# A change to a kernel

A Trainium2 kernel in Tile. Each change is traced through the code before it is run; then its result is given, and at the end why.

## The inputs

From the reference program:

~~~python
kernel_name = 'mk_xattn_ffn_d2_seqx_r8_22d154'
~~~

The reference program's inputs, by name, type and shape:

~~~text
x: float32 [32, 56, 256]
ctx_2048: float32 [32, 1500, 256]
mask_BxS2_bk0: bool [32, 1500]
L0_xattn_decay: float32 []
L0_xattn_W_in: float32 [256, 256]
L0_xattn_b_in: float32 [256]
L0_xattn_W_out: float32 [256, 256]
L0_xattn_b_out: float32 [256]
L0_xattn_gamma: float32 [256]
L0_xattn_beta: float32 [256]
L0_ffn_gate_w: float32 [16, 256]
L0_ffn_w_gate: float32 [16, 176, 256]
L0_ffn_w_up: float32 [16, 176, 256]
L0_ffn_w_down: float32 [16, 256, 176]
L1_ffn_gate_w: float32 [2, 256]
L1_ffn_w_gate: float32 [2, 1024, 256]
L1_ffn_w_up: float32 [2, 1024, 256]
L1_ffn_w_down: float32 [2, 256, 1024]
~~~

## The kernel

This version passes the check below.

~~~python
from contextlib import ExitStack
import concourse.bass as bass
import concourse.tile as tile
from concourse import mybir
from concourse.masks import make_identity
from concourse._compat import with_exitstack
F32 = mybir.dt.float32
U8 = mybir.dt.uint8
AF = mybir.ActivationFunctionType
ALU = mybir.AluOpType
AX = mybir.AxisListType
PSUM = bass.MemoryType.PSUM
DRAM = bass.MemoryType.DRAM
P = 128
B, S, D, T = 32, 56, 256, 1500
KD = D // P
NP = B // 2
GP = 4
NG = NP // GP
TOK = 2 * S
GT = GP * TOK
TA = 11
TM = P * TA
TR = T - TM
NCH = TA + 1
E0, F0, K0 = 16, 176, 6
NF0 = E0 * F0 // P
E1, F1 = 2, 1024
NF1 = E1 * F1 // P
EPS = 1e-5
BIG = 1e30
ISC = 1.0 / 16.0
@with_exitstack
def xattn_ffn_kernel(
    ctx: ExitStack,
    tc: tile.TileContext,
    x: bass.AP,
    cx: bass.AP,
    mask: bass.AP,
    decay: bass.AP,
    w_in: bass.AP,
    b_in: bass.AP,
    w_out: bass.AP,
    b_out: bass.AP,
    gamma: bass.AP,
    beta: bass.AP,
    gw0: bass.AP,
    wg0: bass.AP,
    wu0: bass.AP,
    wd0: bass.AP,
    gw1: bass.AP,
    wg1: bass.AP,
    wu1: bass.AP,
    wd1: bass.AP,
    out: bass.AP,
):
    nc = tc.nc
    V, A, PE, G = nc.vector, nc.scalar, nc.tensor, nc.gpsimd
    const = ctx.enter_context(tc.tile_pool(name="const", bufs=1))
    small = ctx.enter_context(tc.tile_pool(name="small", bufs=3))
    rows = ctx.enter_context(tc.tile_pool(name="rows", bufs=2))
    cpool = ctx.enter_context(tc.tile_pool(name="ctx", bufs=4))
    dram = ctx.enter_context(tc.tile_pool(name="scratch", bufs=1, space=DRAM))
    ident = const.tile([P, P], F32, name="ident")
    make_identity(nc, ident)
    flip = const.tile([P, P], F32, name="flip")
    G.memset(flip, 0.0)
    G.affine_select(
        out=flip, in_=flip, compare_op=ALU.not_equal, fill=1.0,
        base=-(P - 1), pattern=[[1, P]], channel_multiplier=1,
    )
    ones = const.tile([P, P], F32, name="ones")
    G.memset(ones, 1.0)
    eps = const.tile([P, 1], F32, name="eps")
    G.memset(eps, EPS)
    xr = const.tile([P, NP, D], F32, name="xr")
    G.memset(xr, 0.0)
    gw0_sb = const.tile([P, KD, E0], F32, name="gw0_sb")
    gw1_sb = const.tile([P, KD, E1], F32, name="gw1_sb")
    xnp = const.tile([P, KD, NP * P], F32, name="xnp")
    def load_ctx(b):
        c = cpool.tile([P, NCH, D], F32, tag="ctx", name=f"ctx{b}")
        nc.sync.dma_start(
            out=c[:, 0:TA, :], in_=cx[b, 0:TM, :].rearrange("(p j) d -> p j d", j=TA)
        )
        nc.sync.dma_start(out=c[0:TR, TA, :], in_=cx[b, TM:T, :])
        return c
    def chunk(j):
        return P if j < TA else TR
    def norm_scales(src, n):
        st = small.tile([P, GP, 6], F32, tag="st", name="st")
        mv = small.tile([P, GP, 2], F32, tag="mv", name="mv")
        rs = small.tile([P, GP], F32, tag="rs", name="rs")
        for q in range(n):
            V.bn_stats(out=st[:, q, :], in_=src[:, q, :])
            V.bn_aggr(out=mv[:, q, :], in_=st[:, q, :])
        A.activation(rs[:, :n], mv[:, :n, 1], AF.Sqrt, bias=eps)
        V.reciprocal(rs[:, :n], rs[:, :n])
        return mv, rs
    def norm(dst, src, n):
        mv, rs = norm_scales(src, n)
        for q in range(n):
            V.tensor_scalar(
                dst[:, q, :], src[:, q, :], mv[:, q, 0:1], rs[:, q : q + 1],
                ALU.subtract, ALU.mult,
            )
    with tc.tile_pool(name="w0", bufs=1) as w0p:
        wg0_sb = w0p.tile([P, KD, E0 * F0], F32, name="wg0_sb")
        wu0_sb = w0p.tile([P, KD, E0 * F0], F32, name="wu0_sb")
        wd0_sb = w0p.tile([P, NF0, D], F32, name="wd0_sb")
        with tc.tile_pool(name="p1", bufs=1) as p1, tc.tile_pool(
            name="p1_ps", bufs=2, space=PSUM
        ) as ps, tc.tile_pool(name="p1_acc", bufs=1, space=PSUM) as psa:
            kd = p1.tile([1, 4], F32, name="kd")
            nc.sync.dma_start(out=kd[:, 0:1], in_=decay)
            V.scalar_tensor_tensor(
                kd[:, 1:2], kd[:, 0:1], -1.0, kd[:, 0:1], ALU.mult, ALU.min
            )
            A.activation(kd[:, 1:2], kd[:, 1:2], AF.Exp)
            V.tensor_scalar(kd[:, 2:3], kd[:, 1:2], 1.0, None, ALU.add)
            V.reciprocal(kd[:, 2:3], kd[:, 2:3])
            V.tensor_scalar(kd[:, 3:4], kd[:, 0:1], 0.0, kd[:, 1:2], ALU.is_ge, ALU.max)
            V.tensor_tensor(kd[:, 3:4], kd[:, 3:4], kd[:, 2:3], ALU.mult)
            crow = p1.tile([1, T], F32, name="crow")
            V.tensor_tensor_scan(
                crow, kd[:, 3:4].to_broadcast([1, T]), ones[0:1, 0:1].to_broadcast([1, T]), 0.0,
                ALU.mult, ALU.add,
            )
            ccol = p1.tile([P, NCH], F32, name="ccol")
            xv = x.rearrange("(p h) s d -> h s p d", h=2)
            for h in range(2):
                nc.scalar.dma_start(out=xr[64 * h : 64 * h + S, :, :], in_=xv[h])
            nc.scalar.dma_start(out=gw0_sb, in_=gw0)
            nc.scalar.dma_start(out=gw1_sb, in_=gw1)
            win_sb = p1.tile([P, KD, D], F32, name="win_sb")
            wout_sb = p1.tile([P, KD, D], F32, name="wout_sb")
            bin_sb = p1.tile([P, KD], F32, name="bin_sb")
            bout_sb = p1.tile([1, D], F32, name="bout_sb")
            gam = p1.tile([P, D], F32, name="gam")
            bet = p1.tile([P, D], F32, name="bet")
            nc.scalar.dma_start(out=win_sb, in_=w_in)
            nc.scalar.dma_start(out=wout_sb, in_=w_out)
            nc.scalar.dma_start(out=bin_sb, in_=b_in)
            nc.scalar.dma_start(out=bout_sb, in_=b_out)
            nc.scalar.dma_start(out=gam, in_=gamma.partition_broadcast(P))
            nc.scalar.dma_start(out=bet, in_=beta.partition_broadcast(P))
            cz = p1.tile([P, NCH, 2 * B - 1], F32, name="cz")
            G.memset(cz, 0.0)
            cr = ps.tile([P, 512], F32, tag="ps", name="cr")
            crv = crow[:, TR:T].rearrange("o (p j) -> o j p", j=TA)
            for j in range(TA):
                PE.matmul(
                    cr[:, j : j + 1], lhsT=crv[:, j, :], rhs=ones[0:1, 0:1], start=True, stop=True
                )
            PE.matmul(
                cr[0:TR, TA : TA + 1], lhsT=crow[:, 0:TR], rhs=ones[0:1, 0:1],
                start=True, stop=True,
            )
            V.tensor_copy(ccol[:, 0:TA], cr[:, 0:TA])
            V.tensor_copy(ccol[0:TR, TA : TA + 1], cr[0:TR, TA : TA + 1])
            cf = ps.tile([P, 512], F32, tag="ps", name="cf")
            PE.matmul(cf[:, 0:TA], lhsT=flip, rhs=ccol[:, 0:TA], start=True, stop=True)
            for j in range(TA):
                V.tensor_copy(cz[:, j, B - 1 : B], cf[:, TA - 1 - j : TA - j])
            cg = ps.tile([P, 512], F32, tag="ps", name="cg")
            PE.matmul(
                cg[0:TR, 0:1], lhsT=flip[0:TR, P - TR : P], rhs=ccol[0:TR, TA : TA + 1],
                start=True, stop=True,
            )
            V.tensor_copy(cz[0:TR, TA, B - 1 : B], cg[0:TR, 0:1])
            acc = psa.tile([P, D], F32, name="acc")
            ncq = NCH // 4
            w0_after = {12: (wg0_sb, wg0), 18: (wu0_sb, wu0), 24: (wd0_sb, wd0)}
            for b in range(B):
                c = load_ctx(b)
                if b in w0_after:
                    sb, w = w0_after[b]
                    nc.sync.dma_start(out=sb, in_=w)
                for m in range(ncq):
                    for g in range(4):
                        j = 4 * m + g
                        r = chunk(j)
                        PE.matmul(
                            acc[32 * g : 32 * g + 32, :],
                            lhsT=cz[0:r, j, B - 1 - b : 2 * B - 1 - b],
                            rhs=c[0:r, j, :],
                            start=(b == 0 and m == 0),
                            stop=(b == B - 1 and m == ncq - 1),
                        )
            xn0 = p1.tile([P, NP, D], F32, name="xn0")
            for g in range(NG):
                gs = slice(GP * g, GP * g + GP)
                norm(xn0[:, gs, :], xr[:, gs, :], GP)
                for p in range(GP * g, GP * g + GP):
                    G.tensor_tensor(xr[:, p, :], xr[:, p, :], bet, ALU.add)
            sel4 = p1.tile([P, B], F32, name="sel4")
            V.tensor_reduce(sel4, ident.rearrange("p (g b) -> p b g", b=B), AX.X, ALU.add)
            selb = p1.tile([B, B, 64], F32, name="selb")
            V.tensor_copy(selb, ident[0:B, 0:B].unsqueeze(2).to_broadcast([B, B, 64]))
            selbf = selb.rearrange("q b s -> q (b s)")
            cs = p1.tile([P, 1], F32, name="cs")
            V.tensor_reduce(cs, cz[:, :, B - 1], AX.X, ALU.add)
            cp = ps.tile([P, 512], F32, tag="ps", name="cp")
            PE.matmul(cp[:, 0:1], lhsT=ones, rhs=cs, start=True, stop=True)
            call = p1.tile([P, 1], F32, name="call")
            V.tensor_copy(call, cp[:, 0:1])
            bcol = p1.tile([P, KD], F32, name="bcol")
            V.tensor_scalar(bcol, bin_sb, call, 1.0 / T, ALU.mult, ALU.mult)
            acc_sb = p1.tile([P, D], F32, name="acc_sb")
            V.tensor_copy(acc_sb, acc)
            sp = ps.tile([P, 512], F32, tag="ps", name="sp")
            for k in range(KD):
                PE.matmul(
                    sp[:, k * B : (k + 1) * B], lhsT=acc_sb[:, k * P : (k + 1) * P], rhs=sel4,
                    start=True, stop=True,
                )
            s_sb = p1.tile([P, KD, B], F32, name="s_sb")
            V.tensor_copy(s_sb.rearrange("p k b -> p (k b)"), sp[:, 0 : KD * B])
            hp = ps.tile([P, 512], F32, tag="ps", name="hp")
            h_sb = p1.tile([P, KD, B], F32, name="h_sb")
            for e in range(KD):
                for k in range(KD):
                    PE.matmul(
                        hp[:, e * B : (e + 1) * B],
                        lhsT=win_sb[:, k, e * P : (e + 1) * P], rhs=s_sb[:, k, :],
                        start=(k == 0), stop=(k == KD - 1),
                    )
            for e in range(KD):
                V.tensor_scalar(
                    h_sb[:, e, :], hp[:, e * B : (e + 1) * B], 1.0 / T, bcol[:, e : e + 1],
                    ALU.mult, ALU.add,
                )
            mp = ps.tile([P, 512], F32, tag="ps", name="mp")
            for k in range(KD):
                PE.matmul(
                    mp[0:B, 0:D], lhsT=h_sb[:, k, :], rhs=wout_sb[:, k, :],
                    start=(k == 0), stop=False,
                )
            PE.matmul(mp[0:B, 0:D], lhsT=ones[0:1, 0:B], rhs=bout_sb, start=False, stop=True)
            m_sb = p1.tile([B, D], F32, name="m_sb")
            V.tensor_copy(m_sb, mp[0:B, 0:D])
            for g in range(NG):
                gs = slice(GP * g, GP * g + GP)
                for p in range(GP * g, GP * g + GP):
                    bp = ps.tile([P, 512], F32, tag="ps", name="bp")
                    PE.matmul(
                        bp[:, 0:D], lhsT=selbf[:, p * P : (p + 1) * P], rhs=m_sb,
                        start=True, stop=True,
                    )
                    V.tensor_tensor(xn0[:, p, :], xn0[:, p, :], bp[:, 0:D], ALU.add)
                norm(xn0[:, gs, :], xn0[:, gs, :], GP)
                for p in range(GP * g, GP * g + GP):
                    G.tensor_tensor(xn0[:, p, :], xn0[:, p, :], gam, ALU.mult)
                    V.tensor_tensor(xr[:, p, :], xr[:, p, :], xn0[:, p, :], ALU.add)
        ctxs = {b: load_ctx(b) for b in range(4)}
        def normed_rows(g):
            xn = rows.tile([P, GP, D], F32, tag="xn", name="xn")
            norm(xn, xr[:, GP * g : GP * g + GP, :], GP)
            return xn
        def experts(g, pools, nf, ne, xnT, wg, wu, wd, weight):
            wk, pgu, py = pools
            ys = [py.tile([P, GT], F32, tag=f"y{k}", name=f"y{k}") for k in range(KD)]
            hs = {}
            for i in range(nf + 1):
                if i < nf:
                    gp = pgu.tile([P, GT], F32, tag="gp", name="gp")
                    up = pgu.tile([P, GT], F32, tag="up", name="up")
                    for w, o in ((wg, gp), (wu, up)):
                        for k in range(KD):
                            PE.matmul(
                                o, lhsT=w[:, k, i * P : (i + 1) * P], rhs=xnT[:, k, :],
                                start=(k == 0), stop=(k == KD - 1),
                            )
                    sg = wk.tile([P, GT], F32, tag="sg", name="sg")
                    A.activation(sg, gp, AF.Silu)
                    V.tensor_tensor(sg, sg, up, ALU.mult)
                    hh = wk.tile([P, GT], F32, tag="hh", name="hh")
                    V.tensor_tensor(hh, sg, weight(i), ALU.mult)
                    hs[i] = hh
                if i > 0:
                    hh = hs.pop(i - 1)
                    for k in range(KD):
                        PE.matmul(
                            ys[k], lhsT=wd[:, i - 1, k * P : (k + 1) * P], rhs=hh,
                            start=(i == 1), stop=(i == nf),
                        )
            return ys
        def add_back(g, ys, yT, pm):
            for k in range(KD):
                A.copy(
                    yT[:, k, :].rearrange("p (b s) -> p b s", s=64)[:, :, 0:S],
                    ys[k].rearrange("p (b s) -> p b s", s=S),
                )
            for q in range(GP):
                tp = pm.tile([P, 512], F32, tag="pm", name="tp")
                for k in range(KD):
                    PE.transpose(
                        tp[:, k * P : (k + 1) * P], yT[:, k, q * P : (q + 1) * P], ident
                    )
                p = GP * g + q
                V.tensor_tensor(xr[:, p, :], xr[:, p, :], tp[:, 0:D], ALU.add)
        def group_T(wk, pm, xn):
            xnT = wk.tile([P, KD, GT], F32, tag="xnT", name="xnT")
            for q in range(GP):
                tp = pm.tile([P, 512], F32, tag="pm", name="tp")
                for k in range(KD):
                    PE.transpose(
                        tp[:, k * P : (k + 1) * P], xn[:, q, k * P : (k + 1) * P], ident
                    )
                for k in range(KD):
                    V.tensor_copy(
                        xnT[:, k, q * TOK : (q + 1) * TOK].rearrange("p (h s) -> p h s", s=S),
                        tp[:, k * P : (k + 1) * P].rearrange("p (h s) -> p h s", s=64)[:, :, 0:S],
                    )
            return xnT
        def gate_probs(pm, xnT, gw, ne):
            lp = pm.tile([P, 512], F32, tag="pm", name="lp")
            for q in range(GP):
                for k in range(KD):
                    PE.matmul(
                        lp[0:TOK, q * ne : (q + 1) * ne],
                        lhsT=xnT[:, k, q * TOK : (q + 1) * TOK], rhs=gw[:, k, :],
                        start=(k == 0), stop=(k == KD - 1),
                    )
            lv = lp[0:TOK, 0 : GP * ne].rearrange("p (q e) -> p q e", e=ne)
            mx = small.tile([TOK, GP], F32, tag="mx", name="mx")
            V.tensor_reduce(mx, lv, AX.X, ALU.max)
            pr = small.tile([TOK, GP, ne + 2], F32, tag=f"pr{ne}", name="pr")
            V.memset(pr[:, :, ne : ne + 2], -1.0)
            pv = pr[:, :, 0:ne]
            V.tensor_tensor(pv, lv, mx.unsqueeze(2).to_broadcast([TOK, GP, ne]), ALU.subtract)
            A.activation(pv, pv, AF.Exp)
            V.tensor_reduce(mx, pv, AX.X, ALU.add)
            V.reciprocal(mx, mx)
            V.tensor_tensor(pv, pv, mx.unsqueeze(2).to_broadcast([TOK, GP, ne]), ALU.mult)
            return pr
        def spread(g, pm, wk, cw, ne):
            tp = pm.tile([P, 512], F32, tag="pm", name="tp")
            for q in range(GP):
                PE.transpose(tp[0:ne, q * TOK : (q + 1) * TOK], cw[:, q, :], ident[0:TOK, 0:TOK])
            cT = wk.tile([ne, GT], F32, tag="cT", name="cT")
            V.tensor_copy(cT, tp[0:ne, 0:GT])
            cd = dram.tile([ne, GT], F32, tag=f"cw{ne}_{g}", name=f"cw{ne}_{g}")
            nc.sync.dma_start(out=cd, in_=cT)
            return cd
        with tc.tile_pool(name="f0", bufs=2) as wk, tc.tile_pool(
            name="f0y", bufs=1
        ) as yp, tc.tile_pool(name="f0c", bufs=6) as cwp, tc.tile_pool(
            name="f0_gu", bufs=2, space=PSUM
        ) as pgu, tc.tile_pool(name="f0_y", bufs=1, space=PSUM) as py, tc.tile_pool(
            name="f0_m", bufs=2, space=PSUM
        ) as pm:
            yT = yp.tile([P, KD, GP * P], F32, name="yT")
            G.memset(yT, 0.0)
            def route0(g):
                xnT = group_T(wk, pm, normed_rows(g))
                pr = gate_probs(pm, xnT, gw0_sb, E0)
                m8 = small.tile([TOK, GP, 8], F32, tag="m8", name="m8")
                rp = small.tile([TOK, GP, E0 + 2], F32, tag="rp", name="rp")
                for q in range(GP):
                    V.max(out=m8[:, q, :], in_=pr[:, q, 0:E0])
                V.memset(m8[:, :, K0:8], -1.0)
                for q in range(GP):
                    V.match_replace(
                        out=rp[:, q, :], in_to_replace=m8[:, q, :], in_values=pr[:, q, :],
                        imm_value=0.0,
                    )
                cw = small.tile([TOK, GP, E0], F32, tag="cw0", name="cw")
                V.tensor_tensor(cw, pr[:, :, 0:E0], rp[:, :, 0:E0], ALU.subtract)
                return xnT, spread(g, pm, wk, cw, E0)
            def weight0(cd):
                def one(i):
                    t = cwp.tile([P, GT], F32, tag="cwb", name="cwb")
                    r = 0
                    while r < P:
                        e = (i * P + r) // F0
                        n = min(P, (e + 1) * F0 - i * P) - r
                        nc.sync.dma_start(
                            out=t[r : r + n, :], in_=cd[e, :].partition_broadcast(n)
                        )
                        r += n
                    return t
                return one
            routed = route0(0)
            for g in range(NG):
                ahead = route0(g + 1) if g + 1 < NG else None
                xnT, cd = routed
                ys = experts(
                    g, (wk, pgu, py), NF0, E0, xnT, wg0_sb, wu0_sb, wd0_sb, weight0(cd)
                )
                add_back(g, ys, yT, pm)
                xn = normed_rows(g)
                for q in range(GP):
                    tp = pm.tile([P, 512], F32, tag="pm", name="tp")
                    for k in range(KD):
                        PE.transpose(
                            tp[:, k * P : (k + 1) * P], xn[:, q, k * P : (k + 1) * P], ident
                        )
                    p = GP * g + q
                    A.copy(
                        xnp[:, :, p * P : (p + 1) * P],
                        tp[:, 0:D].rearrange("p (k c) -> p k c", c=P),
                    )
                routed = ahead
    w1p = ctx.enter_context(tc.tile_pool(name="w1", bufs=1))
    wg1_sb = w1p.tile([P, KD, E1 * F1], F32, name="wg1_sb")
    wu1_sb = w1p.tile([P, KD, E1 * F1], F32, name="wu1_sb")
    wd1_sb = w1p.tile([P, NF1, D], F32, name="wd1_sb")
    for sb, w in ((wg1_sb, wg1), (wu1_sb, wu1), (wd1_sb, wd1)):
        nc.gpsimd.dma_start(out=sb, in_=w)
    widths = [512, 512, T - 1024]
    with tc.tile_pool(name="at", bufs=1) as at, tc.tile_pool(
        name="ctxT", bufs=3
    ) as ctp, tc.tile_pool(name="at2", bufs=2) as at2, tc.tile_pool(
        name="at_tr", bufs=2, space=PSUM
    ) as ptr, tc.tile_pool(name="at_sc", bufs=3, space=PSUM) as psc, tc.tile_pool(
        name="at_pt", bufs=2, space=PSUM
    ) as ppt, tc.tile_pool(name="at_o", bufs=1, space=PSUM) as po:
        def transposed(b):
            c = ctxs[b]
            cT = ctp.tile([P, KD, T], F32, tag="cT", name="cT")
            for k in range(KD):
                for n in range(3):
                    tp = ptr.tile([P, 512], F32, tag="tr", name="tp")
                    for jj in range(4):
                        r = chunk(4 * n + jj)
                        PE.transpose(
                            tp[:, jj * P : jj * P + r],
                            c[0:r, 4 * n + jj, k * P : (k + 1) * P],
                            ident[0:r, 0:r],
                        )
                    dst = cT[:, k, 512 * n : 512 * n + widths[n]]
                    if n == 1:
                        V.tensor_copy(dst, tp[:, 0 : widths[n]])
                    else:
                        A.copy(dst, tp[:, 0 : widths[n]])
            return cT
        def mask_terms(p):
            mu = at.tile([P, T], U8, tag="mu", name="mu")
            for h in range(2):
                nc.sync.dma_start(
                    out=mu[64 * h : 64 * h + 64, :], in_=mask[2 * p + h, :].partition_broadcast(64)
                )
            mf = at2.tile([P, T], F32, tag="mf", name="mf")
            G.tensor_scalar(
                mf[:, 0:TM].rearrange("q (j p) -> q j p", p=P),
                mu[:, 0:TM].rearrange("q (p j) -> q j p", j=TA),
                -1.0, BIG, ALU.add, ALU.mult,
            )
            G.tensor_scalar(mf[:, TM:T], mu[:, TM:T], -1.0, BIG, ALU.add, ALU.mult)
            return mf
        def scores(p, cTs, mf):
            sc = at2.tile([P, T], F32, tag="sc", name="sc")
            mx3 = small.tile([P, 4], F32, tag="mx3", name="mx3")
            for n in range(3):
                w = widths[n]
                cols = slice(512 * n, 512 * n + w)
                sp = psc.tile([P, 512], F32, tag="sp", name="sp")
                for k in range(KD):
                    for h in range(2):
                        PE.matmul(
                            sp[64 * h : 64 * h + 64, 0:w],
                            lhsT=xnp[:, k, p * P + 64 * h : p * P + 64 * h + 64],
                            rhs=cTs[h][:, k, cols],
                            start=(k == 0), stop=(k == KD - 1),
                        )
                V.tensor_tensor_reduce(
                    out=sc[:, cols], in0=sp[:, 0:w], in1=mf[:, cols], scale=1.0,
                    scalar=-3.0e38, op0=ALU.add, op1=ALU.max, accum_out=mx3[:, n : n + 1],
                )
            V.tensor_reduce(mx3[:, 3:4], mx3[:, 0:3], AX.X, ALU.max)
            return sc, mx3
        def attend(p, sc, mx3):
            nb = small.tile([P, 3], F32, tag="nb", name="nb")
            V.tensor_scalar(nb[:, 0:1], mx3[:, 3:4], -ISC, None, ALU.mult)
            A.activation(sc, sc, AF.Exp, bias=nb[:, 0:1], scale=ISC, accum_out=nb[:, 1:2])
            V.reciprocal(nb[:, 1:2], nb[:, 1:2])
            V.tensor_scalar(nb[:, 2:3], mx3[:, 3:4], -0.5 * BIG, None, ALU.is_gt)
            V.tensor_tensor(nb[:, 2:3], nb[:, 2:3], nb[:, 1:2], ALU.mult)
            pT = at.tile([P, NCH, P], F32, tag="pT", name="pT")
            for n in range(3):
                tp = ppt.tile([P, 512], F32, tag="pt", name="tp")
                for jj in range(4):
                    j = 4 * n + jj
                    r = chunk(j)
                    PE.transpose(
                        tp[0:r, jj * P : (jj + 1) * P], sc[:, j * P : j * P + r], ident
                    )
                full = 4 if n < 2 else 3
                V.tensor_copy(
                    pT[:, 4 * n : 4 * n + full, :].rearrange("p j c -> p (j c)"),
                    tp[:, 0 : full * P],
                )
                if full < 4:
                    V.tensor_copy(pT[0:TR, TA, :], tp[0:TR, 3 * P : 4 * P])
            op = po.tile([P, D], F32, tag="op", name="op")
            for j in range(NCH):
                r = chunk(j)
                for h in range(2):
                    PE.matmul(
                        op[64 * h : 64 * h + 64, :],
                        lhsT=pT[0:r, j, 64 * h : 64 * h + 64],
                        rhs=ctxs[2 * p + h][0:r, j, :],
                        start=(j == 0), stop=(j == NCH - 1),
                    )
            V.scalar_tensor_tensor(
                xr[:, p, :], op, nb[:, 2:3], xr[:, p, :], ALU.mult, ALU.add
            )
        mf = mask_terms(0)
        cTs = [transposed(0), transposed(1)]
        for p in range(NP):
            sc, mx3 = scores(p, cTs, mf)
            if p + 1 < NP:
                mf = mask_terms(p + 1)
                cTs = [transposed(2 * p + 2), transposed(2 * p + 3)]
            attend(p, sc, mx3)
            for h in range(2):
                del ctxs[2 * p + h]
                if 2 * p + h + 4 < B:
                    ctxs[2 * p + h + 4] = load_ctx(2 * p + h + 4)
    ov = out.rearrange("(p h) s d -> h s p d", h=2)
    with tc.tile_pool(name="f1", bufs=2) as wk, tc.tile_pool(
        name="f1y", bufs=1
    ) as yp, tc.tile_pool(name="f1c", bufs=2) as cwp, tc.tile_pool(
        name="f1_gu", bufs=2, space=PSUM
    ) as pgu, tc.tile_pool(name="f1_y", bufs=1, space=PSUM) as py, tc.tile_pool(
        name="f1_m", bufs=2, space=PSUM
    ) as pm:
        yT = yp.tile([P, KD, GP * P], F32, name="yT1")
        G.memset(yT, 0.0)
        def route1(g):
            xnT = group_T(wk, pm, normed_rows(g))
            pr = gate_probs(pm, xnT, gw1_sb, E1)
            cw = small.tile([TOK, GP, E1], F32, tag="cw1", name="cw")
            V.tensor_tensor(cw[:, :, 0:1], pr[:, :, 0:1], pr[:, :, 1:2], ALU.is_ge)
            V.tensor_tensor(cw[:, :, 1:2], pr[:, :, 1:2], pr[:, :, 0:1], ALU.is_gt)
            V.tensor_tensor(cw, cw, pr[:, :, 0:E1], ALU.mult)
            cd = spread(g, pm, wk, cw, E1)
            ws = []
            for e in range(E1):
                t = cwp.tile([P, GT], F32, tag=f"cwb{e}", name=f"cwb{e}")
                nc.sync.dma_start(out=t, in_=cd[e, :].partition_broadcast(P))
                ws.append(t)
            return xnT, ws
        routed = route1(0)
        for g in range(NG):
            ahead = route1(g + 1) if g + 1 < NG else None
            xnT, ws = routed
            ys = experts(
                g, (wk, pgu, py), NF1, E1, xnT, wg1_sb, wu1_sb, wd1_sb,
                lambda i: ws[i // (F1 // P)],
            )
            add_back(g, ys, yT, pm)
            for h in range(2):
                nc.sync.dma_start(
                    out=ov[h][:, GP * g : GP * g + GP, :],
                    in_=xr[64 * h : 64 * h + S, GP * g : GP * g + GP, :],
                )
            routed = ahead
def _halves(w):
    return w.reshape(KD, P, -1).transpose(1, 0, 2)
def kernel(**inputs):
    import numpy as np
    import concourse.bacc as bacc
    from concourse.bass_utils import run_bass_kernel_spmd
    a = {k: np.asarray(v) for k, v in inputs.items()}
    def up(w, n):
        return _halves(w.reshape(n, D).T)
    def down(w, n):
        return w.transpose(0, 2, 1).reshape(n // P, P, D).transpose(1, 0, 2)
    feeds = [
        ("x", a["x"]),
        ("cx", a["ctx_2048"]),
        ("mask", a["mask_BxS2_bk0"]),
        ("decay", a["L0_xattn_decay"].reshape(1, 1)),
        ("w_in", _halves(a["L0_xattn_W_in"].T)),
        ("b_in", a["L0_xattn_b_in"].reshape(KD, P).T),
        ("w_out", _halves(a["L0_xattn_W_out"].T)),
        ("b_out", a["L0_xattn_b_out"].reshape(1, D)),
        ("gamma", a["L0_xattn_gamma"]),
        ("beta", a["L0_xattn_beta"]),
        ("gw0", _halves(a["L0_ffn_gate_w"].T)),
        ("wg0", up(a["L0_ffn_w_gate"], E0 * F0)),
        ("wu0", up(a["L0_ffn_w_up"], E0 * F0)),
        ("wd0", down(a["L0_ffn_w_down"], E0 * F0)),
        ("gw1", _halves(a["L1_ffn_gate_w"].T)),
        ("wg1", up(a["L1_ffn_w_gate"], E1 * F1)),
        ("wu1", up(a["L1_ffn_w_up"], E1 * F1)),
        ("wd1", down(a["L1_ffn_w_down"], E1 * F1)),
    ]
    nc = bacc.Bacc("TRN2", target_bir_lowering=False, num_devices=1)
    arrays, args = {}, []
    for name, v in feeds:
        v = np.ascontiguousarray(v)
        arrays[f"in_{name}"] = v
        args.append(
            nc.dram_tensor(
                f"in_{name}", v.shape, mybir.dt.from_np(v.dtype), kind="ExternalInput"
            ).ap()
        )
    args.append(nc.dram_tensor("out_0", (B, S, D), F32, kind="ExternalOutput").ap())
    with tile.TileContext(nc) as tc:
        xattn_ffn_kernel(tc, *args)
    r = run_bass_kernel_spmd(nc, [arrays], core_ids=[0])
    return r.results[0]["out_0"]
~~~

## The check

Each version is built for the chip and then run in the instruction-level simulator with its race detector on. The run must end, and the outputs must be finite and agree with the reference within bounds. A version can fail by a data race, a semaphore race, a deadlock, NaN or inf, wrong values, a read of memory that it has not written, or a refusal by the build. The simulator fills memory that was never written with NaN and refuses most reads of bytes that still belong to an earlier tile. Tile gives a tile its slot at its first write; tiles of one tag take their slots in the order in which the code first writes them, while other ready work may be reordered; a deadlock over slots is found when the kernel is built.

## Change 1, to the kernel above

~~~diff
--- before.py
+++ after.py
@@ -19,10 +19,13 @@
 NG = NP // GP
 TOK = 2 * S
 GT = GP * TOK
-TA = 11
-TM = P * TA
-TR = T - TM
-NCH = TA + 1
+NCH = 12
+TP = T // NCH
+Q = 32
+NE = D // Q
+TS = 112
+NCTX = 6
+QT = [min(Q, TP - Q * a) for a in range(4)]
 E0, F0, K0 = 16, 176, 6
 NF0 = E0 * F0 // P
 E1, F1 = 2, 1024
@@ -59,7 +62,7 @@
     const = ctx.enter_context(tc.tile_pool(name="const", bufs=1))
     small = ctx.enter_context(tc.tile_pool(name="small", bufs=3))
     rows = ctx.enter_context(tc.tile_pool(name="rows", bufs=2))
-    cpool = ctx.enter_context(tc.tile_pool(name="ctx", bufs=4))
+    cpool = ctx.enter_context(tc.tile_pool(name="ctx", bufs=1))
     dram = ctx.enter_context(tc.tile_pool(name="scratch", bufs=1, space=DRAM))
     ident = const.tile([P, P], F32, name="ident")
     make_identity(nc, ident)
@@ -77,16 +80,18 @@
     G.memset(xr, 0.0)
     gw0_sb = const.tile([P, KD, E0], F32, name="gw0_sb")
     gw1_sb = const.tile([P, KD, E1], F32, name="gw1_sb")
-    xnp = const.tile([P, KD, NP * P], F32, name="xnp")
+    xd = dram.tile([D, NP, P], F32, name="xd")
+    cbuf = [cpool.tile([P, NCH, D], F32, tag=f"ctx{i}", name=f"ctx{i}") for i in range(NCTX)]
+    for c in cbuf:
+        G.memset(c[3 * Q : P], 0.0)
+    loads = [0]
     def load_ctx(b):
-        c = cpool.tile([P, NCH, D], F32, tag="ctx", name=f"ctx{b}")
-        nc.sync.dma_start(
-            out=c[:, 0:TA, :], in_=cx[b, 0:TM, :].rearrange("(p j) d -> p j d", j=TA)
-        )
-        nc.sync.dma_start(out=c[0:TR, TA, :], in_=cx[b, TM:T, :])
+        c = cbuf[loads[0] % NCTX]
+        loads[0] += 1
+        cb = cx[b].rearrange("(p j) d -> p j d", j=NCH)
+        nc.sync.dma_start(out=c[0:TS], in_=cb[0:TS])
+        nc.sync.dma_start(out=c[TS:TP], in_=cb[TS:TP])
         return c
-    def chunk(j):
-        return P if j < TA else TR
     def norm_scales(src, n):
         st = small.tile([P, GP, 6], F32, tag="st", name="st")
         mv = small.tile([P, GP, 2], F32, tag="mv", name="mv")
@@ -147,27 +152,20 @@
             cz = p1.tile([P, NCH, 2 * B - 1], F32, name="cz")
             G.memset(cz, 0.0)
             cr = ps.tile([P, 512], F32, tag="ps", name="cr")
-            crv = crow[:, TR:T].rearrange("o (p j) -> o j p", j=TA)
-            for j in range(TA):
+            crv = crow.rearrange("o (p j) -> o j p", j=NCH)
+            for j in range(NCH):
                 PE.matmul(
-                    cr[:, j : j + 1], lhsT=crv[:, j, :], rhs=ones[0:1, 0:1], start=True, stop=True
-                )
+                    cr[0:TP, j : j + 1], lhsT=crv[:, j, :], rhs=ones[0:1, 0:1],
+                    start=True, stop=True,
+                )
+            V.tensor_copy(ccol[0:TP, :], cr[0:TP, 0:NCH])
+            cf = ps.tile([P, 512], F32, tag="ps", name="cf")
             PE.matmul(
-                cr[0:TR, TA : TA + 1], lhsT=crow[:, 0:TR], rhs=ones[0:1, 0:1],
+                cf[0:TP, 0:NCH], lhsT=flip[0:TP, P - TP : P], rhs=ccol[0:TP, :],
                 start=True, stop=True,
             )
-            V.tensor_copy(ccol[:, 0:TA], cr[:, 0:TA])
-            V.tensor_copy(ccol[0:TR, TA : TA + 1], cr[0:TR, TA : TA + 1])
-            cf = ps.tile([P, 512], F32, tag="ps", name="cf")
-            PE.matmul(cf[:, 0:TA], lhsT=flip, rhs=ccol[:, 0:TA], start=True, stop=True)
-            for j in range(TA):
-                V.tensor_copy(cz[:, j, B - 1 : B], cf[:, TA - 1 - j : TA - j])
-            cg = ps.tile([P, 512], F32, tag="ps", name="cg")
-            PE.matmul(
-                cg[0:TR, 0:1], lhsT=flip[0:TR, P - TR : P], rhs=ccol[0:TR, TA : TA + 1],
-                start=True, stop=True,
-            )
-            V.tensor_copy(cz[0:TR, TA, B - 1 : B], cg[0:TR, 0:1])
+            for j in range(NCH):
+                V.tensor_copy(cz[0:TP, j, B - 1 : B], cf[0:TP, NCH - 1 - j : NCH - j])
             acc = psa.tile([P, D], F32, name="acc")
             ncq = NCH // 4
             w0_after = {12: (wg0_sb, wg0), 18: (wu0_sb, wu0), 24: (wd0_sb, wd0)}
@@ -179,11 +177,10 @@
                 for m in range(ncq):
                     for g in range(4):
                         j = 4 * m + g
-                        r = chunk(j)
                         PE.matmul(
                             acc[32 * g : 32 * g + 32, :],
-                            lhsT=cz[0:r, j, B - 1 - b : 2 * B - 1 - b],
-                            rhs=c[0:r, j, :],
+                            lhsT=cz[0:TP, j, B - 1 - b : 2 * B - 1 - b],
+                            rhs=c[0:TP, j, :],
                             start=(b == 0 and m == 0),
                             stop=(b == B - 1 and m == ncq - 1),
                         )
@@ -195,9 +192,6 @@
                     G.tensor_tensor(xr[:, p, :], xr[:, p, :], bet, ALU.add)
             sel4 = p1.tile([P, B], F32, name="sel4")
             V.tensor_reduce(sel4, ident.rearrange("p (g b) -> p b g", b=B), AX.X, ALU.add)
-            selb = p1.tile([B, B, 64], F32, name="selb")
-            V.tensor_copy(selb, ident[0:B, 0:B].unsqueeze(2).to_broadcast([B, B, 64]))
-            selbf = selb.rearrange("q b s -> q (b s)")
             cs = p1.tile([P, 1], F32, name="cs")
             V.tensor_reduce(cs, cz[:, :, B - 1], AX.X, ALU.add)
             cp = ps.tile([P, 512], F32, tag="ps", name="cp")
@@ -243,16 +237,18 @@
                 gs = slice(GP * g, GP * g + GP)
                 for p in range(GP * g, GP * g + GP):
                     bp = ps.tile([P, 512], F32, tag="ps", name="bp")
-                    PE.matmul(
-                        bp[:, 0:D], lhsT=selbf[:, p * P : (p + 1) * P], rhs=m_sb,
-                        start=True, stop=True,
-                    )
+                    for h in range(2):
+                        PE.matmul(
+                            bp[64 * h : 64 * h + 64, 0:D],
+                            lhsT=ident[0:B, 2 * p + h : 2 * p + h + 1].to_broadcast([B, 64]),
+                            rhs=m_sb, start=True, stop=True,
+                        )
                     V.tensor_tensor(xn0[:, p, :], xn0[:, p, :], bp[:, 0:D], ALU.add)
                 norm(xn0[:, gs, :], xn0[:, gs, :], GP)
                 for p in range(GP * g, GP * g + GP):
                     G.tensor_tensor(xn0[:, p, :], xn0[:, p, :], gam, ALU.mult)
                     V.tensor_tensor(xr[:, p, :], xr[:, p, :], xn0[:, p, :], ALU.add)
-        ctxs = {b: load_ctx(b) for b in range(4)}
+        ctxs = {b: load_ctx(b) for b in range(NCTX)}
         def normed_rows(g):
             xn = rows.tile([P, GP, D], F32, tag="xn", name="xn")
             norm(xn, xr[:, GP * g : GP * g + GP, :], GP)
@@ -396,10 +392,10 @@
                         PE.transpose(
                             tp[:, k * P : (k + 1) * P], xn[:, q, k * P : (k + 1) * P], ident
                         )
-                    p = GP * g + q
-                    A.copy(
-                        xnp[:, :, p * P : (p + 1) * P],
-                        tp[:, 0:D].rearrange("p (k c) -> p k c", c=P),
+                    xt = wk.tile([P, KD, P], F32, tag="xt", name="xt")
+                    A.copy(xt, tp[:, 0:D].rearrange("p (k c) -> p k c", c=P))
+                    nc.sync.dma_start(
+                        out=xd[:, GP * g + q, :].rearrange("(k p) c -> p k c", p=P), in_=xt
                     )
                 routed = ahead
     w1p = ctx.enter_context(tc.tile_pool(name="w1", bufs=1))
@@ -408,116 +404,108 @@
     wd1_sb = w1p.tile([P, NF1, D], F32, name="wd1_sb")
     for sb, w in ((wg1_sb, wg1), (wu1_sb, wu1), (wd1_sb, wd1)):
         nc.gpsimd.dma_start(out=sb, in_=w)
-    widths = [512, 512, T - 1024]
     with tc.tile_pool(name="at", bufs=1) as at, tc.tile_pool(
-        name="ctxT", bufs=3
+        name="ctxT", bufs=4
     ) as ctp, tc.tile_pool(name="at2", bufs=2) as at2, tc.tile_pool(
-        name="at_tr", bufs=2, space=PSUM
-    ) as ptr, tc.tile_pool(name="at_sc", bufs=3, space=PSUM) as psc, tc.tile_pool(
-        name="at_pt", bufs=2, space=PSUM
-    ) as ppt, tc.tile_pool(name="at_o", bufs=1, space=PSUM) as po:
-        def transposed(b):
-            c = ctxs[b]
-            cT = ctp.tile([P, KD, T], F32, tag="cT", name="cT")
-            for k in range(KD):
-                for n in range(3):
-                    tp = ptr.tile([P, 512], F32, tag="tr", name="tp")
-                    for jj in range(4):
-                        r = chunk(4 * n + jj)
-                        PE.transpose(
-                            tp[:, jj * P : jj * P + r],
-                            c[0:r, 4 * n + jj, k * P : (k + 1) * P],
-                            ident[0:r, 0:r],
-                        )
-                    dst = cT[:, k, 512 * n : 512 * n + widths[n]]
-                    if n == 1:
-                        V.tensor_copy(dst, tp[:, 0 : widths[n]])
-                    else:
-                        A.copy(dst, tp[:, 0 : widths[n]])
+        name="at_sc", bufs=1, space=PSUM
+    ) as psc, tc.tile_pool(name="at_pt", bufs=2, space=PSUM) as ppt, tc.tile_pool(
+        name="at_o", bufs=2, space=PSUM
+    ) as po:
+        def transposed(b, n):
+            cT = ctp.tile([P, NCH, NE // 2, Q], F32, tag="cT", name="cT")
+            V.transpose(
+                out=cT.rearrange("p j e q -> p j (e q)"),
+                in_=ctxs[b][:, :, P * n : P * n + P],
+            )
             return cT
+        def queries(p):
+            xq = at2.tile([P, NE, P], F32, tag="xq", name="xq")
+            for a in range(4):
+                nc.sync.dma_start(
+                    out=xq[Q * a : Q * a + Q, :, :],
+                    in_=xd[:, p, :].rearrange("(e q) c -> q e c", q=Q),
+                )
+            return xq
         def mask_terms(p):
             mu = at.tile([P, T], U8, tag="mu", name="mu")
             for h in range(2):
                 nc.sync.dma_start(
                     out=mu[64 * h : 64 * h + 64, :], in_=mask[2 * p + h, :].partition_broadcast(64)
                 )
-            mf = at2.tile([P, T], F32, tag="mf", name="mf")
+            mf = at.tile([P, NCH, TP], F32, tag="mf", name="mf")
             G.tensor_scalar(
-                mf[:, 0:TM].rearrange("q (j p) -> q j p", p=P),
-                mu[:, 0:TM].rearrange("q (p j) -> q j p", j=TA),
-                -1.0, BIG, ALU.add, ALU.mult,
-            )
-            G.tensor_scalar(mf[:, TM:T], mu[:, TM:T], -1.0, BIG, ALU.add, ALU.mult)
+                mf, mu.rearrange("q (p j) -> q j p", j=NCH), -1.0, BIG, ALU.add, ALU.mult
+            )
             return mf
-        def scores(p, cTs, mf):
-            sc = at2.tile([P, T], F32, tag="sc", name="sc")
-            mx3 = small.tile([P, 4], F32, tag="mx3", name="mx3")
-            for n in range(3):
-                w = widths[n]
-                cols = slice(512 * n, 512 * n + w)
-                sp = psc.tile([P, 512], F32, tag="sp", name="sp")
-                for k in range(KD):
-                    for h in range(2):
+        def scores(p, cTs, xq, mf):
+            sps = [psc.tile([P, 512], F32, tag=f"sp{a}", name=f"sp{a}") for a in range(4)]
+            for e in range(NE):
+                for h in range(2):
+                    for a in range(4):
                         PE.matmul(
-                            sp[64 * h : 64 * h + 64, 0:w],
-                            lhsT=xnp[:, k, p * P + 64 * h : p * P + 64 * h + 64],
-                            rhs=cTs[h][:, k, cols],
-                            start=(k == 0), stop=(k == KD - 1),
+                            sps[a][64 * h : 64 * h + 64, 0 : NCH * QT[a]],
+                            lhsT=xq[Q * a : Q * a + Q, e, 64 * h : 64 * h + 64],
+                            rhs=cTs[e // 4][h][Q * a : Q * a + Q, :, e % 4, 0 : QT[a]],
+                            start=(e == 0), stop=(e == NE - 1),
                         )
+            sc = at2.tile([P, NCH, TP], F32, tag="sc", name="sc")
+            mx = small.tile([P, 5], F32, tag="mx", name="mx")
+            for a in range(4):
+                cols = slice(Q * a, Q * a + QT[a])
                 V.tensor_tensor_reduce(
-                    out=sc[:, cols], in0=sp[:, 0:w], in1=mf[:, cols], scale=1.0,
-                    scalar=-3.0e38, op0=ALU.add, op1=ALU.max, accum_out=mx3[:, n : n + 1],
-                )
-            V.tensor_reduce(mx3[:, 3:4], mx3[:, 0:3], AX.X, ALU.max)
-            return sc, mx3
-        def attend(p, sc, mx3):
+                    out=sc[:, :, cols],
+                    in0=sps[a][:, 0 : NCH * QT[a]].rearrange("p (j q) -> p j q", j=NCH),
+                    in1=mf[:, :, cols], scale=1.0,
+                    scalar=-3.0e38, op0=ALU.add, op1=ALU.max, accum_out=mx[:, a : a + 1],
+                )
+            V.tensor_reduce(mx[:, 4:5], mx[:, 0:4], AX.X, ALU.max)
+            return sc, mx
+        def softmax(sc, mx):
             nb = small.tile([P, 3], F32, tag="nb", name="nb")
-            V.tensor_scalar(nb[:, 0:1], mx3[:, 3:4], -ISC, None, ALU.mult)
+            V.tensor_scalar(nb[:, 0:1], mx[:, 4:5], -ISC, None, ALU.mult)
             A.activation(sc, sc, AF.Exp, bias=nb[:, 0:1], scale=ISC, accum_out=nb[:, 1:2])
             V.reciprocal(nb[:, 1:2], nb[:, 1:2])
-            V.tensor_scalar(nb[:, 2:3], mx3[:, 3:4], -0.5 * BIG, None, ALU.is_gt)
+            V.tensor_scalar(nb[:, 2:3], mx[:, 4:5], -0.5 * BIG, None, ALU.is_gt)
             V.tensor_tensor(nb[:, 2:3], nb[:, 2:3], nb[:, 1:2], ALU.mult)
+            return nb
+        def turned(sc):
             pT = at.tile([P, NCH, P], F32, tag="pT", name="pT")
             for n in range(3):
                 tp = ppt.tile([P, 512], F32, tag="pt", name="tp")
                 for jj in range(4):
-                    j = 4 * n + jj
-                    r = chunk(j)
-                    PE.transpose(
-                        tp[0:r, jj * P : (jj + 1) * P], sc[:, j * P : j * P + r], ident
-                    )
-                full = 4 if n < 2 else 3
-                V.tensor_copy(
-                    pT[:, 4 * n : 4 * n + full, :].rearrange("p j c -> p (j c)"),
-                    tp[:, 0 : full * P],
-                )
-                if full < 4:
-                    V.tensor_copy(pT[0:TR, TA, :], tp[0:TR, 3 * P : 4 * P])
-            op = po.tile([P, D], F32, tag="op", name="op")
+                    PE.transpose(tp[0:TP, jj * P : (jj + 1) * P], sc[:, 4 * n + jj, :], ident)
+                A.copy(
+                    pT[0:TP, 4 * n : 4 * n + 4, :].rearrange("p j c -> p (j c)"), tp[0:TP, :]
+                )
+            return pT
+        def attend(p, pT, nb):
+            op = po.tile([P, 512], F32, tag="op", name="op")
             for j in range(NCH):
-                r = chunk(j)
                 for h in range(2):
                     PE.matmul(
-                        op[64 * h : 64 * h + 64, :],
-                        lhsT=pT[0:r, j, 64 * h : 64 * h + 64],
-                        rhs=ctxs[2 * p + h][0:r, j, :],
+                        op[64 * h : 64 * h + 64, 0:D],
+                        lhsT=pT[0:TP, j, 64 * h : 64 * h + 64],
+                        rhs=ctxs[2 * p + h][0:TP, j, :],
                         start=(j == 0), stop=(j == NCH - 1),
                     )
             V.scalar_tensor_tensor(
-                xr[:, p, :], op, nb[:, 2:3], xr[:, p, :], ALU.mult, ALU.add
-            )
-        mf = mask_terms(0)
-        cTs = [transposed(0), transposed(1)]
-        for p in range(NP):
-            sc, mx3 = scores(p, cTs, mf)
-            if p + 1 < NP:
-                mf = mask_terms(p + 1)
-                cTs = [transposed(2 * p + 2), transposed(2 * p + 3)]
-            attend(p, sc, mx3)
+                xr[:, p, :], op[:, 0:D], nb[:, 2:3], xr[:, p, :], ALU.mult, ALU.add
+            )
             for h in range(2):
                 del ctxs[2 * p + h]
-                if 2 * p + h + 4 < B:
-                    ctxs[2 * p + h + 4] = load_ctx(2 * p + h + 4)
+                if 2 * p + h + NCTX < B:
+                    ctxs[2 * p + h + NCTX] = load_ctx(2 * p + h + NCTX)
+        with tc.manual_schedule(engines={mybir.EngineType.PE}):
+            before = None
+            for p in range(NP):
+                xq, mf = queries(p), mask_terms(p)
+                cTs = [[transposed(2 * p + h, n) for h in range(2)] for n in range(2)]
+                sc, mx = scores(p, cTs, xq, mf)
+                nb = softmax(sc, mx)
+                if before:
+                    attend(*before)
+                before = (p, turned(sc), nb)
+            attend(*before)
     ov = out.rearrange("(p h) s d -> h s p d", h=2)
     with tc.tile_pool(name="f1", bufs=2) as wk, tc.tile_pool(
         name="f1y", bufs=1
~~~

### Trace

1. Hunks in order.
- Constants: NCH=12, TP=125, Q=32, NE=8, TS=112, NCTX=6, QT=[32,32,32,29].
- `cpool` goes to bufs=1 with six tags `ctx0..5`. `xnp` is replaced by DRAM tile `xd`. `G.memset(c[96:128])` is added, and `load_ctx` rotates over `cbuf` with two DMAs.
- The decay column uses the 125×12 layout; `cg` is removed.
- The `acc` matmuls contract over 0:TP.
- `selb` is removed; `bp` is written by two matmuls with a broadcast `ident` column.
- `ctxs` preloads six buffers.
- New tag `xt` in `f0`, DMA into `xd`.
- Attention pools: `ctxT` bufs=4, PSUM `sp0..3`, `pt`×2, `op`×2.
- New: `V.transpose`, `queries`, row-tiled `scores`, `softmax`, `turned`, deferred `attend`, and `manual_schedule` on PE.

2. SBUF in the first phase, bytes per partition, with tiles padded to 32 B per partition.
- const: ident, flip, ones 1536; eps 32; xr 16384; gw0 128; gw1 32. Total 18112.
- ctx: 6×12288 = 73728. Before: 49152 plus xnp 16384, so net +8192.
- w0: 3×22528 = 67584. rows: 2×4096 = 8192.
- small ×3: st 96, mv 32, rs 32, mx 32, pr16 288, pr2 64, m8 128, rp 288, cw0 256, cw1 32, nb 32 give 1280, ×3 = 3840.
- p1: kd 32, crow 6016, ccol 64, win and wout 4096, bin 32, bout 1024, gam and bet 2048, cz 3040, xn0 16384, sel4 128, cs/call/bcol 96, acc_sb 1024, s_sb and h_sb 512, m_sb 1024. Total 35520.
- Sum 206976. The removed `selb` (8192) cancels the growth; only mx3 (96) leaves in addition. About 208 KiB = 212992 is usable, so it fits.

3. SBUF in the later phases. The base is 18112+73728+8192+3840 = 103872.
- f0: w0 67584; wk 2×(3584+1792+1792+1792+1024) = 19968; yT 4096; cwb 10752. Total 206272, which fits.
- Attention: w1 49152; at 1504+6016+6144 = 13664; ctxT 4×6144 = 24576; at2 2×(4096+6016) = 20224. Total 211488, under about 212,800 by about 1,300 B. The exact usable figure is given only as approximate, so this margin stays a risk.
- For comparison, the passing version held 18112+16384+49152+8192+3936+49152+7648+36000+24064 = 212640 in that phase, which is larger. The new total is therefore below a total that built.
- PSUM: 4+2+2 = 8 banks.

4. Buffer rotation. Does a load overwrite a live context?
- Phase one uses loads 0..31. The preload uses loads 32..37, so batch b sits in slot (2+b)%6.
- `attend(0)` loads b=6,7 as loads 38,39 into slots 2,3, the slots of b=0,1, after their last matmul read.
- `attend(p)` is traced in trip p+1. Trip p needs batches 2p and 2p+1, loaded by `attend(p-3)` in trip p-2. Trip 3 needs 6,7, which were loaded in trip 1.
- Last load: p=12 gives 24+h+6 = 30,31. `transposed` in trip p+1 reads other slots than the ones `attend(p)` reloads.
- Each buffer is one tile, and Tile tracks the write-after-read on it.

5. Unwritten rows. `V.transpose` reads all 128 partitions, while the DMAs write 0:112 and 112:125. The memset covers 96:128, starts on a quadrant, and rows 125..127 stay zero. `mf`, `sc` and `pT[0:TP]` are written over all the ranges that are read. `sps[3]` is written and read over 0:348 columns.

6. Decay weights. `ccol[p,j] = crow[12p+j]`. `flip[0:125, 3:128][k,m]` is 1 where k+m+3=127, so m=124-k. Then `cz[p,j] = crow[12(124-p)+11-j] = crow[1499-t]` with t=12p+j, the same reversal as before. Rows 125..127 of `cz` stay zero for `cs`.

7. Broadcast matmul. `lhsT[k,m] = ident[k,2p+h]` for all 64 columns selects row 2p+h of `m_sb`, the same value as `selbf`. The halves write quadrants 0-1 and 2-3, each a complete group. The Trainium skill does not say whether a step-0 stationary operand is accepted; its tensor-engine page gives a column-step range from -1023 to 1024 for fast weight load, which includes 0. This stays an open build risk.

8. Scores arithmetic.
- The Trainium skill, "VectorE: DVE Perf Modes", states that the DVE transposes 32×32 blocks independently. So `cT[32a+i, j, e, q] = ctx[32a+q, j, 128n+32e+i]`.
- `xd[k·128+p, pair, c]` holds feature d=k·128+p. `xq[32a+q, e, c] = xd[32e+q]`, replicated in each quadrant.
- Matmul (e,h,a) contracts features 32e..32e+31 through `cTs[e//4][h][.., e%4]`. For e=5: 128+32 = 160 = 32·5, which matches.
- Output column (j,q) is token 12(32a+q)+j, stored at `sc[:, j, 32a+q]`. `mf[:, j, p] = mu[12p+j]` agrees.
- The shapes of `out` [128,12,128] and `in_` [128,12,128] match; `in_` is strided in its middle dim only.

9. PSUM groups. Each row tile a has its own tile `sps[a]`, hence its own bank, which avoids the collision between row tiles. The Trainium skill, "PSUM — Partial Sum Buffer", states that a start flag clears only the quadrants written, so h=1 at e=0 leaves the bits of h=0 intact. Operands start at partition 32a on both sides, 96 included; outputs start at 0 or 64. Widths are 384 and 348, under 512.

10. Slots under the fixed PE order: scores(p+1), attend(p), turned(p+1).
- `cT` needs four live tiles and has four; they are freed by scores(p), which precedes.
- `sps` are freed by the reduces of pair p on DVE, which of pair p's PE work need only scores(p).
- `pT` has one slot; its writer in turned(p+1) is traced after attend(p), the reader, and the transposes that feed it follow attend(p) on PE.
- `mf` and `mu` have one slot each, freed by earlier-traced readers. `sc`, `xq` have two and `nb` three, with two live.
- Every dependency points backward in trace order, so no cycle forms. On the sync queue, the loads in `attend(p)` wait on matmuls that need only earlier DMAs.
- The `mx` tag is shared with `gate_probs` and is sized to the larger tile, 20 B.
- The lines defining `manual_schedule` are not printed; nothing is inferred from them.

11. DRAM round trip. `xd` is a pool tile, written per pair in phase f0 under that name and read in `queries`; Tile's dependency tracking orders the read behind the writes. All 16 pairs are written, with rows of 512 B contiguous.

12. Weighing. The indices, slot rotation, bank use and space all close. No fault is certain. The remaining doubts are refusals by the build: the 3-D `V.transpose`, the step-0 `lhsT`, and the strided 3-D `rhs`. The riskiest new access is the full-partition transpose of `ctxs[b]`, closed by `G.memset(c[3 * Q : P], 0.0)`. The forecast is a pass, with a build refusal next most likely.

Verdict before the run: it passes the check (chance of passing: 66 in 100).

### Result

The version passed the check. It also gave the right result on a Trainium2 chip.

## Why change 1 passed

A near version read memory that it had not written, or went out of bounds:

~~~text
RuntimeError: Attempt to read data for sbuf tensor ctx0_933 (id: 91) accessed memory that's potentially conflicting with
  - ctx2_193 (line 86, id: 28)
~~~

From that version to this one:

~~~diff
--- before.py
+++ after.py
@@ -63,5 +63,5 @@
     small = ctx.enter_context(tc.tile_pool(name="small", bufs=3))
     rows = ctx.enter_context(tc.tile_pool(name="rows", bufs=2))
-    cpool = ctx.enter_context(tc.tile_pool(name="ctx", bufs=NCTX))
+    cpool = ctx.enter_context(tc.tile_pool(name="ctx", bufs=1))
     dram = ctx.enter_context(tc.tile_pool(name="scratch", bufs=1, space=DRAM))
     ident = const.tile([P, P], F32, name="ident")
@@ -82,10 +82,11 @@
     gw1_sb = const.tile([P, KD, E1], F32, name="gw1_sb")
     xd = dram.tile([D, NP, P], F32, name="xd")
-    seen = set()
+    cbuf = [cpool.tile([P, NCH, D], F32, tag=f"ctx{i}", name=f"ctx{i}") for i in range(NCTX)]
+    for c in cbuf:
+        G.memset(c[3 * Q : P], 0.0)
+    loads = [0]
     def load_ctx(b):
-        c = cpool.tile([P, NCH, D], F32, tag="ctx", name=f"ctx{b}")
-        if b < NCTX and b not in seen:
-            seen.add(b)
-            G.memset(c[3 * Q : P], 0.0)
+        c = cbuf[loads[0] % NCTX]
+        loads[0] += 1
         cb = cx[b].rearrange("(p j) d -> p j d", j=NCH)
         nc.sync.dma_start(out=c[0:TS], in_=cb[0:TS])
~~~

The most fragile access is `V.transpose(... in_=ctxs[b][:, :, P * n : P * n + P])`. It reads all 128 partitions, while the two DMAs in `load_ctx` write only `c[0:TS]` and `c[TS:TP]`, partitions 0..124. Partitions 125..127 must be written under the same tile name. Here `cbuf` holds six tiles that live through the whole kernel, and `G.memset(c[3 * Q : P], 0.0)` writes 96..127 of each before any load.

The near version made a fresh tile per load under `tag="ctx"`, and the `seen` set limited the memset to the first six loads of the first phase. The reload in `ctxs = {b: load_ctx(b) ...}` made a new `ctx0` with no memset. Its rows 125..127 still held an earlier tile's bytes, which fits the message: `ctx0_933` conflicting with `ctx2_193`. With six rotating slots, load 32 falls on the slot of load 2 (32 mod 6 = 2). The message does not name the reader; by the code it is the transpose, since the matmuls of the first phase and of `attend` read only rows `0:TP` of a context tile.

The deciding rule is the simulator's, as stated in the check: most reads of bytes that still belong to an earlier tile are refused, and this one was. Zeros left in a slot do not count for a new tile. The near version on a chip: not run.

The trace in hindsight. Step 5 decided the case, with step 4 noting that each buffer is one tile; step 12 named the same access and memset. The sums recount: 206976, 206272, 211488 and 212640. The trace did not spell out that the memset holds only because the tiles persist across loads, which the near version shows. Step 10 took the PE order as fixed by `manual_schedule`, and inferred nothing from the lines defining it, which are not printed. The pass in the simulator, and the right result on the chip, settle the open doubts for this version: the attention-phase space margin, the 3-D `V.transpose`, the step-0 `lhsT` and the strided 3-D `rhs`.

To carry over. When a new instruction reads partitions that the load does not fill, check that the padding is written under the name of the very tile being read. A memset done once per slot covers a persistent tile, not a fresh tile that rotates into that slot.
